# A change to a kernel

A Trainium2 kernel in Tile. Each change is traced through the code before it is run; then its result is given, and at the end why.

## The inputs

From the reference program:

~~~python
kernel_name = 'mk_conv_attn_hybrid_d2_conv_nhwc128_65abf6'
~~~

The reference program's inputs, by name, type and shape:

~~~text
x: float32 [16, 56, 56, 128]
L0_conv_w_qkv: float32 [128, 384]
L0_conv_pos_emb: float32 [13, 13]
L0_conv_w_out: float32 [128, 128]
L0_conv_b_out: float32 [128]
L1_attn_W: float32 [384, 128]
L1_attn_b: float32 [384]
L1_ffn_W: float32 [128, 128]
L1_ffn_V: float32 [128, 128]
L1_ffn_gamma: float32 [128]
L1_ffn_beta: float32 [128]
~~~

## The kernel

This version passes the check below. Parts that the changes do not touch are left out, as marked.

~~~python
import heapq
from contextlib import ExitStack
import concourse.bass as bass
import concourse.tile as tile
from concourse import mybir
from concourse.masks import make_identity, make_upper_triangular
from concourse._compat import with_exitstack
F32 = mybir.dt.float32
AF = mybir.ActivationFunctionType
ALU = mybir.AluOpType
AX = mybir.AxisListType
WS = 7
DISP = 3
NEG = -1e30
HEADS, HD = 4, 32
U_ORDER = (7, 0, 1, 2, 3, 4, 5, 6)
KB = 8
WARM = 16
TOL2 = 2.0 ** -38
class Buf:
    def __init__(self, tag):
        self.tag = tag
        self.place = None
class Step:
    def __init__(self, engine, cost, rank, emit, after, takes, drops, lag):
        self.engine, self.cost, self.rank, self.emit = engine, cost, rank, emit
        self.takes, self.drops, self.lag = takes, drops, lag
        self.tiles = False
        self.then = []
        self.missing = 0
        for a in after:
            if a is not None:
                a.then.append(self)
                self.missing += 1
class Plan:
    HOP = 0.06
    MARGIN = 0.12
    PASSES = 30
    AHEAD = 30.0
    SWITCH = 0.1
    NEAR = 3.0
    def __init__(self, bufs):
        self.bufs = dict(bufs)
        self.steps = []
    def step(self, engine, cost, rank, emit, after=(), takes=(), drops=(), lag=None):
        if isinstance(cost, tuple):
            cost, lag = cost
        lag = cost if lag is None else lag
        if engine not in ("PE", "SP"):
            lag += self.MARGIN
        s = Step(engine, cost, rank, emit, after, takes, drops, lag)
        s.n = len(self.steps)
        self.steps.append(s)
        return s
    def run(self, missing, then, rank, gate, begin=None, done=None):
        events, ready, busy, tiles = [], {}, {}, {}
        start = [None] * len(self.steps)
        n = 0
        def push(t, kind, s):
            nonlocal n
            n += 1
            heapq.heappush(events, (t, n, kind, s))
# ... lines 63 to 116 left out
    def forwards(self, rank):
# ... lines 118 to 123 left out
        def begin(s):
            takes = [d for d in s.takes if d not in where]
            if not all(left[d.tag] for d in takes):
                return False
            for d in takes:
                where[d], before = left[d.tag].pop(0)
                if before is not None:
                    behind.setdefault(s.n, []).extend(users[before])
            return True
        def done(s):
            for d in s.drops:
                count[d] -= 1
                if not count[d]:
                    left[d.tag].append((where[d], d))
        start, end = self.run(
            [s.missing for s in self.steps],
            [s.then for s in self.steps],
            rank,
            [0.0] * len(self.steps),
            begin,
            done,
        )
        if any(t is None for t in start):
            return None
        return start, end, where, behind
    def backwards(self, start, end, behind):
        then = [[] for _ in self.steps]
        missing = [len(s.then) for s in self.steps]
# ... lines 152 to 196 left out
):
    nc = tc.nc
    B, H, W, C = x.shape
    P = 128
    T = H * W
    CH = 2 * W
    NCH = T // CH
    CK = P
    G = 4
    GT = G * CK
    GROUPS = [(t0, [CK] * G) for t0 in range(0, T - GT + 1, GT)]
    GROUPS.append((T // GT * GT, [T % GT]))
    assert T % GT == CK // 2
    NG = len(GROUPS)
    assert H % NG == 0 and NCH % NG == 0
    SIDE = H + DISP
    NW = W // WS
    WT = WS * WS
    UT = NW * WT
    NU = H // WS
    const = ctx.enter_context(tc.tile_pool(name="const", bufs=1))
    dram = ctx.enter_context(
        tc.tile_pool(name="dram", bufs=1, space=bass.MemoryType.DRAM)
    )
    NJ = CH // KB
    NQ = B // 4
    Q4 = 4 * NCH
    PADQ = P - Q4
    x3_d = dram.tile([B * T + PADQ * CH, C], F32, name="x3_d")
    xs_d = dram.tile([NJ, P, B - 1, KB, NCH], F32, name="xs_d")
    hold = ctx.enter_context(tc.tile_pool(name="hold", bufs=1))
    xt_bufs = [hold.tile([P, NCH, C], F32, name=f"xt_buf{i}") for i in range(3)]
    xw_bufs = [hold.tile([P, NU, 512], F32, name=f"xw_buf{i}") for i in range(2)]
    oT_buf0 = hold.tile([P, NU, 512], F32, name="oT_buf0")
    spare = [hold.tile([P, NCH, C], F32, name=f"spare{i}") for i in range(2)]
    staged = hold.tile([P, CH, NCH], F32, name="staged")
    def group_tokens(g):
        return GROUPS[g][0], GROUPS[g][0] + sum(GROUPS[g][1])
    def chunks_of(g, xt):
        return xt[: GROUPS[g][1][0], G * g : G * g + len(GROUPS[g][1]), :]
    def whole_chunks(g, xt):
        return xt[:, G * g : G * g + len(GROUPS[g][1]), :]
    def tokens_of(g, image):
        t0, t1 = group_tokens(g)
        return image[t0:t1].rearrange("(k p) c -> p k c", p=GROUPS[g][1][0])
    def load_group(b, xt, g, engine):
        engine.dma_start(
            chunks_of(g, xt), tokens_of(g, x[b].rearrange("h w c -> (h w) c"))
        )
    def load_xs(to, m, first, last):
        nc.sync.dma_start(
            to.rearrange("p n c -> p (n c)").rearrange("p (b f) -> p b f", b=B)[
                :, first:last
            ],
            xs_d[m, :, first:last].rearrange("p b k n -> p b (k n)"),
        )
    def last_xs(to, m):
        part = to.rearrange("p n c -> p (n c)").rearrange(
            "p (b k n) -> p b k n", b=B, k=KB
        )[:, B - 1]
        nc.gpsimd.tensor_copy(part, staged[:, KB * m : KB * (m + 1), :])
    def flat(to):
        dims = " ".join("abc"[: len(to.shape) - 1])
        return to.rearrange(f"p {dims} -> p ({dims})")[:, 0 : NQ * KB * C]
    def load_x3(to, m, first, last):
        src = x3_d.rearrange("(q j) c -> q (j c)", j=CH)[
            :, KB * C * m : KB * C * (m + 1)
        ]
        at = src[Q4 * first : Q4 * (last - 1) + P]
        step = [[at.ap[0][0], P], [Q4 * at.ap[0][0], last - first], at.ap[1]]
        nc.sync.dma_start(
            flat(to).rearrange("p (g f) -> p g f", g=NQ)[:, first:last],
            bass.AP(tensor=at.tensor, offset=at.offset, ap=step),
        )
    ident = const.tile([P, P], F32, name="ident")
    make_identity(nc, ident)
    mhalf = const.tile([P, 1], F32, name="mhalf")
    nc.gpsimd.memset(mhalf, -0.5)
    mean_sb = const.tile([P, P], F32, name="mean_sb")
    nc.gpsimd.memset(mean_sb, 1.0 / C)
    pb_sb = const.tile([P, WT], F32, name="pb_sb")
# ... lines 278 to 280 left out
    def constant(name, shape, src, queue=nc.sync):
        to = const.tile(shape, F32, name=name)
        queue.dma_start(to, src)
        return to
# ... lines 285 to 295 left out
    causal_sb = const.tile([P, P], F32, name="causal_sb")
# ... lines 297 to 300 left out
    bqk_neg = const.tile([P, 2], F32, name="bqk_neg")
    bqk_one = const.tile([P, 2], F32, name="bqk_one")
    awc_sb = const.tile([P, 3 * P], F32, name="awc_sb")
    fwTc_sb = const.tile([P, P], F32, name="fwTc_sb")
    bst = const.tile([P, B * NG, 6], F32, name="bst")
    with ExitStack() as s1:
        keep = s1.enter_context(tc.tile_pool(name="keep", bufs=1))
        work = s1.enter_context(tc.tile_pool(name="work", bufs=2))
        small = s1.enter_context(tc.tile_pool(name="small", bufs=4))
        def bank(buf, p, *dims):
            n = 1
            for m in dims:
                n *= m
            v = banks[buf.place][:p, 0:n]
            return v.rearrange("p (a b) -> p a b", a=dims[0]) if len(dims) > 1 else v
        owned = {}
        def own(buf, *shape):
            key = buf.tag, buf.place
            if key not in owned:
                owned[key] = keep.tile(list(shape), F32, name=f"{buf.tag}_{buf.place}")
            return owned[key]
        NQ2 = 64 + WT
        psum = bass.MemoryType.PSUM
        ps = s1.enter_context(tc.tile_pool(name="ps", bufs=1, space=psum))
        BK = 512
        pairs = [ps.tile([P, 2, BK], F32, name=f"pair{i}") for i in range(2)]
        banks = [ps.tile([P, BK], F32, name=f"bank{i}") for i in range(3)]
        state_bank = ps.tile([P, C + 1], F32, name="state_bank")
# ... lines 329 to 331 left out
        for i in range(2):
            pb = keep.tile([P, 2, NW, 64], F32, name=f"p_buf{i}")
# ... lines 334 to 336 left out
        for i in range(2):
# ... lines 338 to 340 left out
            else:
                xb = keep.tile([P, NW, 64], F32, name=f"x_buf{i}")
# ... lines 343 to 345 left out
        for i in range(2):
            qb = keep.tile([P, UT], F32, name=f"q_buf{i}")
            q_bufs.append(qb)
        v_bufs = []
        for i in range(2):
            vb = keep.tile([P, G, C + 1], F32, name=f"v_buf{i}")
# ... lines 352 to 385 left out
        SLOT = 13.0
        LEAD = 2.6
        made = {}
        def with_bias():
            wm = wmask_sb.rearrange("p a w k -> p (a w) k")
            nc.vector.tensor_tensor(
                wm, wm, pb_sb.unsqueeze(1).to_broadcast([P, 2 * NW, WT]), ALU.add
            )
        def biases_qk():
            nc.vector.tensor_scalar(bqk_neg, bqk_sb, -1.0, None, ALU.mult)
            nc.vector.tensor_scalar(bqk_one, bqk_sb, 1.0, None, ALU.add)
        def centre(w, to, n, after):
            o, bc = {}, Buf("b")
            def means():
                o["pc"] = bank(bc, P, n)
                nc.tensor.matmul(o["pc"], mean_sb, w, start=True, stop=True)
            def less():
                nc.vector.tensor_tensor(to, w, o["pc"], ALU.subtract)
                nc.vector.tensor_scalar(to, to, float(C) ** 0.5, None, ALU.mult)
            s = plan.step("PE", 0.7, -1.0, means, [after], takes=[bc])
            return plan.step("DVE", 1.2, -1.0, less, [s], drops=[bc])
# ... lines 407 to 429 left out
                    def touch(g=g):
                        nc.gpsimd.memset(t["xt"][0:1, G * g, 0:1], 0.0)
# ... lines 432 to 436 left out
                def emit(g=g):
                    load_group(b, t["xt"], g, nc.sync)
# ... lines 439 to 452 left out
        def transpose_group(pt, xg):
            for cc in range(xg.shape[1]):
                nc.tensor.transpose(
                    pt[:, CK * cc : CK * (cc + 1)], xg[:, cc, :], ident
                )
        def part(g, full, mini):
            return full if g < NG - 1 else mini
        def held_by(steps, t0, t1):
            return steps[t0 // GT : (t1 - 1) // GT + 1]
        def image_rows(xw_buf):
            return flat(xw_bufs[xw_buf.place])[:, 0 : SIDE * SIDE].rearrange(
                "p (y c) -> p y c", y=SIDE
            )
        def turned(b, t, loaded, xw_buf, rank):
# ... lines 467 to 473 left out
                def turn(g=g, bt=bt):
                    t0, t1 = group_tokens(g)
                    xg = whole_chunks(g, t["xt"])
                    pt = bank(bt, P, CK * xg.shape[1])
                    o[g] = pt[:, 0 : t1 - t0]
                    transpose_group(pt, xg)
                def copy(g=g):
                    xw = image_rows(xw_buf)
                    t0, t1 = group_tokens(g)
                    at = t0
                    while at < t1:
                        y, c = divmod(at, W)
                        m = 0 if c else (t1 - at) // W
                        n = m * W if m else min(W - c, t1 - at)
                        src = o[g][:, at - t0 : at - t0 + n]
                        if m:
                            src = src.rearrange("p (y c) -> p y c", y=m)
                            nc.scalar.copy(xw[:, y : y + m, 0:W], src)
                        else:
                            nc.scalar.copy(xw[:, y, c : c + n], src)
                        at += n
# ... lines 495 to 512 left out
            R = H // NG
            for j in range(NG):
                def stat(j=j):
                    if o["st"] is None:
                        o["st"] = small.tile(
                            [P, NG, 6], F32, tag="gst", name=f"gst_{b}", bufs=2
                        )
                    rows = image_rows(xw_buf)[:, R * j : R * (j + 1), 0:W]
                    nc.vector.bn_stats(o["st"][:, j, :], rows)
# ... lines 522 to 533 left out
            def again():
                xw = image_rows(xw_buf)
                nc.gpsimd.tensor_copy(xw[:, 0:H, W:SIDE], xw[:, 0:H, 0:DISP])
                nc.gpsimd.tensor_copy(xw[:, H:SIDE, :], xw[:, 0:DISP, :])
            def mean():
                o["mv"] = small.tile([P, 2], F32, tag="mv", name=f"mv_{b}", bufs=2)
                nc.vector.bn_aggr(o["mv"], o["st"].rearrange("p g s -> p (g s)"))
            def group_mean():
                o["pg"] = bank(bg, P, 1)
                nc.tensor.matmul(o["pg"], gavg_sb, o["mv"][:, 0:1], start=True, stop=True)
            def spread():
                o["gm"] = small.tile([P, 1], F32, tag="gm", name=f"gm_{b}", bufs=2)
                nc.vector.tensor_copy(o["gm"], o["pg"])
                d = small.tile([P, 1], F32, tag="gd", name=f"gd_{b}", bufs=2)
                nc.vector.tensor_scalar(d, o["pg"], o["mv"][:, 0:1], None, ALU.subtract)
                o["q"] = small.tile([P, 1], F32, tag="gq", name=f"gq_{b}", bufs=2)
                nc.vector.tensor_scalar(
                    o["q"], d, d, o["mv"][:, 1:2], ALU.mult, ALU.add
                )
            def group_var():
                o["pv"] = bank(bv, P, 1)
                nc.tensor.matmul(o["pv"], gavg_sb, o["q"], start=True, stop=True)
            def eps():
                o["ve"] = small.tile([P, 1], F32, tag="gve", name=f"gve_{b}", bufs=2)
                nc.vector.tensor_scalar(o["ve"], o["pv"], 1e-5, None, ALU.add)
            def root():
                o["rs"] = small.tile([P, 1], F32, tag="grs", name=f"grs_{b}", bufs=2)
                nc.gpsimd.tensor_tensor(o["rs"], o["ve"], mhalf, ALU.pow)
            def weights():
                o["ws"] = work.tile([P, 3 * P], F32, tag="ws", name=f"ws_{b}")
                nc.scalar.activation(o["ws"], wqkv_sb, AF.Copy, scale=o["rs"])
            def shift():
                o["pb"] = bank(bb, P, 3)
                for i in range(3):
                    nc.tensor.matmul(
                        o["pb"][:, i : i + 1],
                        o["ws"][:, i * P : (i + 1) * P],
                        o["gm"],
                        start=True,
                        stop=True,
                    )
            def biases():
                bias = small.tile([P, 3], F32, tag="gbias", name=f"gbias_{b}", bufs=2)
                o["bias"] = bias
                nc.vector.tensor_scalar(
                    bias[:, 0:1], o["pb"][:, 0:1], -(HD**-0.5), None, ALU.mult
                )
                nc.vector.tensor_scalar(
                    bias[:, 1:3], o["pb"][:, 1:3], -1.0, None, ALU.mult
                )
            s = plan.step("DVE", (0.26, 0.35), rk, mean, stats)
            s = plan.step("PE", (0.15, 0.29), rk, group_mean, [s], takes=[bg])
            s = plan.step("DVE", (0.49, 0.57), rk, spread, [s], drops=[bg])
            s = plan.step("PE", (0.16, 0.32), rk, group_var, [s], takes=[bv])
            s = plan.step("DVE", (0.06, 0.15), rk, eps, [s], drops=[bv])
            s = plan.step("POOL", (0.52, 0.55), rk, root, [s])
            ws = plan.step("ACT", (0.52, 0.62), rk, weights, [s])
            s = plan.step("PE", (0.59, 0.73), rk, shift, [ws], takes=[bb])
            s = plan.step("DVE", (0.14, 0.22), rk, biases, [s], drops=[bb])
            ag = plan.step("POOL", (0.70, 0.74), rk, again, copies)
            return o, turns, [*copies, ag], [ws, s]
        def row_parts(u):
            y0 = WS * u + DISP
            if y0 + WS <= H:
                return ((0, y0, WS),)
            return ((0, y0, H - y0), (H - y0, 0, WS - (H - y0)))
        last_turn = [None, None]
        last_score = [None, None]
        last_value = [None, None]
        def window_row(b, u, i, o, t, taken, normed, xw_buf, oT_buf, rank):
            n = f"{b}_{u}"
            d = {}
            bq, bk, bv = Buf("b"), Buf("b"), Buf("b")
            kT, v, s, pT = Buf("kT"), Buf("v"), Buf("s"), Buf("pT")
            asc, apt, apa = Buf("a"), Buf("a"), Buf("a")
            qT = q_bufs[i % 2]
            pr = p_bufs[i % 2]
            nb = 2 * NW
            def gather_windows():
                y = DISP + WS * u
                d["xk"] = x_bufs[i % 2]
                nc.vector.tensor_copy(
                    d["xk"][:, :, 0:WT].rearrange("p w (i j) -> p w i j", i=WS),
                    image_rows(xw_buf)[:, y : y + WS, DISP:SIDE].rearrange(
                        "p i (w j) -> p w i j", w=NW
                    ),
                )
            def proj(j, key, buf):
                xk = d["xk"][:, :, 0:WT]
                d[key] = bank(buf, P, NW, WT)
                nc.tensor.matmul(
                    d[key], o["ws"][:, j * P : (j + 1) * P], xk, start=True, stop=True
                )
            def q_out():
                nc.scalar.activation(
                    qT,
                    d["pq"].rearrange("p w k -> p (w k)"),
                    AF.Identity,
                    bias=o["bias"][:, 0:1],
                    scale=HD**-0.5,
                )
            def k_out():
                d["kT"] = own(kT, P, UT)
                nc.scalar.activation(
                    d["kT"],
                    d["pk"].rearrange("p w k -> p (w k)"),
                    AF.Identity,
                    bias=o["bias"][:, 1:2],
                )
            def values():
                d["pv"] = bank(bv, P, NW // 2, P)
                for w2 in range(NW // 2):
                    nc.tensor.matmul(
                        d["pv"][:, w2, :],
                        d["xk"][:, 2 * w2 : 2 * w2 + 2, :].rearrange(
                            "p w k -> p (w k)"
                        ),
                        o["ws"][:, 2 * P : 3 * P],
                        start=True,
                        stop=True,
                    )
            def v_out():
                d["v"] = own(v, P, NW // 2, P)
                nc.scalar.copy(d["v"], d["pv"])
            def scores():
                sc = pairs[asc.place]
                d["sc"] = sc
                for w in range(NW):
                    for hh in range(2):
                        for hp in range(2):
                            r = HD * (2 * hp + hh)
                            nc.tensor.matmul(
                                sc[64 * hh : 64 * hh + WT, hp, w * WT : (w + 1) * WT],
                                qT[r : r + HD, w * WT : (w + 1) * WT],
                                d["kT"][r : r + HD, w * WT : (w + 1) * WT],
                                start=True,
                                stop=True,
                            )
            def masked():
                d["s"] = own(s, P, 2, NW, WT)
                mask = wmask_sb[:, 1 if u == NU - 1 else 0]
                nc.vector.tensor_tensor(
                    d["s"].rearrange("p h w k -> p h (w k)"),
                    d["sc"][:, :, 0:UT],
                    mask.rearrange("p w k -> p (w k)")
                    .unsqueeze(1)
                    .to_broadcast([P, 2, UT]),
                    ALU.add,
                )
                d["sf"] = d["s"].rearrange("p h w k -> p (h w) k")
            def maxima():
                d["mx"] = small.tile([P, nb], F32, tag="mx", name=f"mx_{n}")
                nc.vector.tensor_reduce(d["mx"], d["sf"], AX.X, ALU.max)
            def minus():
                nc.gpsimd.tensor_tensor(
                    d["sf"],
                    d["sf"],
                    d["mx"].unsqueeze(2).to_broadcast([P, nb, WT]),
                    ALU.subtract,
                )
            prf = pr.rearrange("p h w k -> p (h w) k")[:, :, 0:WT]
            def expo():
                nc.scalar.activation(prf, d["sf"], AF.Exp)
            def sums():
                d["sm"] = small.tile([P, nb], F32, tag="sm", name=f"sm_{n}")
                nc.vector.tensor_reduce(d["sm"], prf, AX.X, ALU.add)
                d["rc"] = small.tile([P, nb], F32, tag="rc", name=f"rc_{n}")
                nc.vector.reciprocal(d["rc"], d["sm"])
            def scaled():
                nc.gpsimd.tensor_tensor(
                    prf, prf, d["rc"].unsqueeze(2).to_broadcast([P, nb, WT]), ALU.mult
                )
            def turn():
                pt = pairs[apt.place].rearrange("p h (w q) -> p h w q", w=NW // 2)
                d["pt"] = pt
                for hp in range(2):
                    for w2 in range(NW // 2):
                        nc.tensor.transpose(
                            pt[:, hp, w2, 0:NQ2],
                            pr[0:NQ2, hp, 2 * w2 : 2 * w2 + 2, :].rearrange(
                                "p w k -> p (w k)"
                            ),
                            ident[0:NQ2, 0:NQ2],
                        )
            def turn_out():
                d["pT"] = own(pT, P, 2, NW // 2, P)
                nc.scalar.copy(d["pT"][..., 0:NQ2], d["pt"][..., 0:NQ2])
            def mix():
                pa = pairs[apa.place]
                d["pa"] = pa
                for w2 in range(NW // 2):
                    for h in range(HEADS):
                        for par in range(2):
                            a = 64 * par
                            nc.tensor.matmul(
                                pa[HD * h : HD * (h + 1), par, w2 * WT : (w2 + 1) * WT],
                                d["v"][a : a + WT, w2, HD * h : HD * (h + 1)],
                                d["pT"][
                                    a : a + WT, h // 2, w2, 64 * (h % 2) : 64 * (h % 2) + WT
                                ],
                                start=True,
                                stop=True,
                            )
            def mix_out():
                if "oT" not in t:
                    t["oT"] = flat(oT_buf0)
                rows = t["oT"][:, DISP : DISP + T].rearrange(
                    "p (y w q j) -> p q w y j", y=H, w=NW // 2, q=2
                )
                first = t["oT"][:, 0:T].rearrange("p (y c) -> p y c", y=H)
                last = NW // 2 - 1
                for par in range(2):
                    src = d["pa"][:, par, 0 : UT // 2].rearrange(
                        "p (w i j) -> p w i j", w=NW // 2, i=WS
                    )
                    for i0, y0, m in row_parts(u):
                        at, ys = slice(i0, i0 + m), slice(y0, y0 + m)
                        pieces = [(rows[:, 0, :, ys], src[:, :, at])]
                        if par:
                            cut = WS - DISP
                            pieces = [
                                (rows[:, 1, 0:last, ys], src[:, 0:last, at]),
                                (rows[:, 1, last, ys, 0:cut], src[:, last, at, 0:cut]),
                                (first[:, ys, 0:DISP], src[:, last, at, cut:WS]),
                            ]
                        for to, piece in pieces:
                            nc.scalar.activation(
                                to, piece, AF.Identity, bias=o["bias"][:, 2:3]
                            )
            st = plan.step
            xk = st("DVE", (0.27, 0.37), rank, gather_windows, [*taken, last_value[i % 2]], drops=[xw_buf])
            pq = st("PE", (0.67, 0.83), rank, lambda: proj(0, "pq", bq), [xk, *normed, last_score[i % 2]], takes=[bq])
            q = st("ACT", (0.48, 0.59), rank, q_out, [pq], drops=[bq])
            pk = st("PE", (0.67, 0.83), rank, lambda: proj(1, "pk", bk), [pq], takes=[bk])
            k = st("ACT", (0.48, 0.59), rank, k_out, [pk], takes=[kT], drops=[bk])
            pv = st("PE", (0.89, 1.06), rank, values, [pk], takes=[bv])
            last_value[i % 2] = pv
            vo = st("ACT", (0.48, 0.59), rank, v_out, [pv], takes=[v], drops=[bv])
            sc = st("PE", (0.88, 0.95), rank, scores, [q, k, last_turn[i % 2]], takes=[asc], drops=[kT])
            last_score[i % 2] = sc
            m = st("DVE", (0.88, 0.97), rank, masked, [sc, None if b else made["mask"]], takes=[s], drops=[asc])
            m = st("DVE", (0.87, 0.96), rank, maxima, [m])
            m = st("POOL", (1.47, 1.51), rank, minus, [m])
            e = st("ACT", (0.77, 0.88), rank, expo, [m], drops=[s])
            m = st("DVE", (1.17, 1.26), rank, sums, [e])
            m = st("POOL", (1.48, 1.52), rank, scaled, [m])
            tu = st("PE", (0.77, 0.94), rank, turn, [m], takes=[apt])
            last_turn[i % 2] = tu
            tu = st("ACT", (0.81, 0.92), rank, turn_out, [tu], takes=[pT], drops=[apt])
            mi = st("PE", (0.74, 0.81), rank, mix, [tu, vo], takes=[apa], drops=[pT, v])
            sc.tiles = mi.tiles = True
            cost = (0.91, 1.04) if u < NU - 1 else (1.47, 1.65)
            return st("ACT", cost, rank, mix_out, [mi], takes=[oT_buf], drops=[apa])
        last_pd = [[], []]
        chain = {"state": None, "kept": None, "buf": None, "project": None, "turn": None}
        def layer_scale(t, g, d, key, rank, after, drops=()):
            n = f"{key}{t['b']}_{g}"
            xg = chunks_of(g, t["xt"])
            np, nk, _ = xg.shape
            def stats():
                st6 = small.tile([P, G, 6], F32, tag="lst", name=f"lst_{n}")
                d["st"] = st6[:np, :nk]
                for cc in range(nk):
                    nc.vector.bn_stats(d["st"][:, cc, :], xg[:, cc, :])
            def join():
                s6 = d["st"].rearrange("p c s -> p s c")
                dm = small.tile([P, G], F32, tag="ld", name=f"ld_{n}")[:np, :nk]
                v = small.tile([P, G], F32, tag="lv", name=f"lv_{n}")[:np, :nk]
                nc.gpsimd.tensor_tensor(dm, s6[:, 1], s6[:, 4], ALU.subtract)
                nc.gpsimd.tensor_tensor(v, s6[:, 2], s6[:, 5], ALU.add)
                nc.gpsimd.tensor_tensor(dm, dm, dm, ALU.mult)
                nc.gpsimd.tensor_scalar(dm, dm, C / 4.0, C * 1e-5, ALU.mult, ALU.add)
                nc.gpsimd.tensor_tensor(v, v, dm, ALU.add)
                rs = small.tile([P, G], F32, tag="lrs", name=f"lrs_{n}")
                d["rs"] = rs[:np, :nk]
                nc.gpsimd.tensor_tensor(
                    d["rs"], v, mhalf[:np].to_broadcast([np, nk]), ALU.pow
                )
            def scale():
                d["xn"] = own(xn, P, G, C)[:, :nk]
                nc.gpsimd.tensor_tensor(
                    d["xn"][:np],
                    xg,
                    d["rs"].unsqueeze(2).to_broadcast([np, nk, C]),
                    ALU.mult,
                )
            def turn():
                pt = bank(bt, P, nk * CK)
                d["pt"] = pt[:, 0 : nk * np]
                transpose_group(pt, d["xn"])
            xn, bt = Buf("xn"), Buf("b")
            s = plan.step("DVE", part(g, (0.78, 0.87), (0.20, 0.28)), rank, stats, after)
            s = plan.step("POOL", part(g, (2.13, 2.17), (1.61, 1.64)), rank, join, [s])
            sc = plan.step(
                "POOL",
                part(g, (1.01, 1.05), (0.36, 0.40)),
                rank,
                scale,
                [s],
                takes=[xn],
                drops=drops,
            )
            s = plan.step(
                "PE",
                part(g, (0.44, 0.60), (0.11, 0.28)),
                rank,
                turn,
                [sc],
                takes=[bt],
                drops=[xn],
            )
            return s, bt, sc
        def store(b, g, t, done, xt_buf, rank):
            def emit():
                nc.sync.dma_start(
                    tokens_of(g, x3_d[T * b : T * (b + 1)]), chunks_of(g, t["xt"])
                )
            stored.setdefault(b, []).append(
                plan.step(
                    "SP",
                    part(g, 2.0, 0.7),
                    rank,
                    emit,
# ... lines 857 to 861 left out
        def token_group(b, g, i, t, turned_x, rows_done, oT_buf, xt_buf, rank):
# ... lines 863 to 870 left out
            def plus_bias():
                nc.gpsimd.tensor_tensor(
                    xg,
                    xg,
                    bout_sb[:np].unsqueeze(1).to_broadcast([np, nk, C]),
                    ALU.add,
                )
            def project():
                po = bank(bo, P, nk, C)
                d["po"] = po[:np]
                for cc in range(nk):
                    nc.tensor.matmul(
                        po[:, cc, :],
                        t["oT"][:, t0 + CK * cc : t0 + CK * (cc + 1)],
                        wout_sb,
                        start=True,
                        stop=True,
                    )
            def plus_attention():
                nc.vector.tensor_tensor(xg, d["po"], xg, ALU.add)
            bo = Buf("b")
            s0 = st("POOL", part(g, (1.23, 1.27), (0.40, 0.45)), rank - SLOT, plus_bias, [turned_x, None if b else issued])
            s1 = st(
                "PE",
                part(g, (0.89, 1.05), (0.22, 0.38)),
                rank,
                project,
# ... lines 898 to 901 left out
            chain["project"] = s1
            s = st("DVE", part(g, (0.61, 0.69), (0.20, 0.28)), rank, plus_attention, [s0, s1], drops=[bo])
            s, bt, scaled = layer_scale(t, g, d, "a", rank, [s])
            def x_out():
                d["xnT"] = own(xnT, P, GT)
                nc.scalar.copy(d["xnT"][:, :nt], d["pt"])
            xnT = Buf("xnT")
            xo = st("ACT", part(g, (0.47, 0.58), (0.11, 0.22)), rank, x_out, [s], takes=[xnT], drops=[bt])
            def feature(j):
                key = f"f{j}"
                bp, r, f = Buf("b"), Buf("r"), Buf(key)
                def proj():
                    d[f"p{j}"] = bank(bp, P, nt)
                    nc.tensor.matmul(
                        d[f"p{j}"],
                        awc_sb[:, j * P : (j + 1) * P],
                        d["xnT"][:, :nt],
                        start=True,
                        stop=True,
                    )
                def relu():
                    d[f"r{j}"] = own(r, P, GT)[:, :nt]
                    nc.scalar.activation(
                        d[f"r{j}"],
                        d[f"p{j}"],
                        AF.Relu,
                        bias=bqk_neg[:, j : j + 1],
                        scale=-1.0,
                    )
                def expo():
                    nc.scalar.activation(d[f"r{j}"], d[f"r{j}"], AF.Exp, scale=-1.0)
                def larger():
                    d[key] = own(f, P, GT)
                    nc.vector.scalar_tensor_tensor(
                        d[key][:, :nt],
                        d[f"p{j}"],
                        bqk_one[:, j : j + 1],
                        d[f"r{j}"],
                        ALU.add,
                        ALU.max,
                    )
                p = st("PE", part(g, (0.86, 1.02), (0.17, 0.33)), rank, proj, [xo, *first], takes=[bp], drops=[xnT])
                s = st("ACT", part(g, (0.58, 0.69), (0.22, 0.31)), rank, relu, [p], takes=[r])
                s = st("ACT", part(g, (0.53, 0.63), (0.16, 0.26)), rank, expo, [s])
# ... lines 946 to 949 left out
            def chunk(f, cc):
                return f[:, CK * cc : CK * (cc + 1)]
            def values():
                pv = bank(bv, P, nk, C)
                d["pv"] = pv[:np]
                for cc in range(nk):
                    nc.tensor.matmul(
                        pv[:, cc, :],
                        chunk(d["xnT"], cc),
                        awc_sb[:, 2 * P : 3 * P],
                        start=True,
                        stop=True,
                    )
            def v_out():
                nc.vector.tensor_tensor(
                    v1[:np, :nk, 0:C],
                    d["pv"],
                    bv_sb[:np].unsqueeze(1).to_broadcast([np, nk, C]),
                    ALU.add,
                )
# ... lines 970 to 972 left out
            def turn_k():
                d["pk"] = bank(bk, P, nk, C)
                for cc in range(nk):
                    nc.tensor.transpose(d["pk"][:, cc, :], chunk(d["f1"], cc), ident)
            def k_out():
                d["k"] = own(k, P, G, C)
                nc.scalar.copy(d["k"], d["pk"])
# ... lines 980 to 983 left out
            def products():
                d["pA"] = bank(bA, P, nk, np)
                for cc in range(nk):
                    nc.tensor.matmul(
                        d["pA"][:, cc, :],
                        chunk(d["f1"], cc),
                        chunk(d["f0"], cc)[:, :np],
                        start=True,
                        stop=True,
                    )
            def A_out():
                d["A"] = own(A, P, G, CK)[:, :nk]
                nc.vector.tensor_tensor(
                    d["A"][:, :, :np],
                    d["pA"],
                    causal_sb[:, :np].unsqueeze(1).to_broadcast([P, nk, np]),
                    ALU.mult,
                )
# ... lines 1002 to 1004 left out
            def attend(cc):
                c = G * g + cc
                if cc == 0:
                    d["pn"] = pairs[apn.place]
                to = d["pn"][:, cc // 2, (C + 1) * (cc % 2) : (C + 1) * (cc % 2 + 1)]
                if c > 0:
                    nc.tensor.matmul(
                        to, chunk(d["f0"], cc), t["states"][c], start=True, stop=False
                    )
                nc.tensor.matmul(
                    to, d["A"][:, cc, :], v1[:, cc, :], start=c == 0, stop=True
                )
            def gather(cc):
                c = G * g + cc
                if c == 0:
                    t["pd"] = state_bank
                nc.tensor.matmul(
                    t["pd"],
                    d["k"][:, cc, :],
                    v1[:, cc, :],
                    start=c == 0,
                    stop=True,
                    skip_group_check=True,
                )
            def copy_state(cc, buf):
                c = G * g + cc
                state = own(buf, P, C + 1)
                nc.scalar.copy(state, t["pd"])
                t.setdefault("states", {})[c + 1] = state
            pns, gt = [], None
            for cc in range(nk):
                takes = [apn] if cc == 0 else []
                drops = [bfq, A]
                if chain["buf"]:
                    drops.append(chain["buf"])
                pn = st(
                    "PE",
                    (0.44, 0.61),
                    rank,
                    lambda cc=cc: attend(cc),
                    [Ao, vo, chain["state"], pns[-1] if pns else None],
                    takes=takes,
                    drops=drops,
                )
                pns.append(pn)
                if g == NG - 1:
                    chain["state"] = chain["buf"] = None
                    continue
                gt = st(
                    "PE",
                    (0.22, 0.39),
                    rank,
# ... lines 1057 to 1059 left out
                )
                chain["buf"] = Buf("state")
                chain["state"] = chain["kept"] = st(
                    "ACT",
# ... lines 1064 to 1070 left out
            def divisors():
                na, ni = max(nk // 2, 1), min(nk, 2)
                pn4 = d["pn"][:np, 0:na, 0 : ni * (C + 1)].rearrange(
                    "p a (i c) -> p a i c", i=ni
                )
                d["pn4"] = pn4
                den = small.tile([P, 2, 2], F32, tag="den", name=f"den_{n}")
                den = den[:np, 0:na, 0:ni]
                nc.vector.tensor_scalar(den, pn4[:, :, :, C], 1e-6, None, ALU.add)
                rd = small.tile([P, 2, 2], F32, tag="rd", name=f"rd_{n}")
                d["rd"] = rd[:np, 0:na, 0:ni]
                nc.vector.reciprocal(d["rd"], den)
            def update():
                for cc in range(nk):
                    nc.vector.scalar_tensor_tensor(
                        xg[:, cc, :],
                        d["pn4"][:, cc // 2, cc % 2, 0:C],
                        d["rd"][:, cc // 2, cc % 2 : cc % 2 + 1],
                        xg[:, cc, :],
                        ALU.mult,
                        ALU.add,
                    )
            s = st("DVE", (0.29, 0.37), rank, divisors, pns)
            up = st("DVE", part(g, (1.04, 1.12), (0.26, 0.34)), rank, update, [s, scaled], drops=[apn])
            store(b, g, t, up, xt_buf, rank)
            s, bt, scaled = layer_scale(t, g, df, "f", rank, [up], [xt_buf])
            def xf_out():
                d["xfT"] = own(xfT, P, GT)[:, :nt]
                nc.scalar.copy(d["xfT"], df["pt"])
            def whole():
                d["pw"] = bank(bw, P, nt)
                nc.tensor.matmul(d["pw"], fwTc_sb, d["xfT"], start=True, stop=True)
            def xs_out():
                if "xsT" not in t:
                    t["xsT"] = staged
                at = t0
                while at < t1:
                    n, j = divmod(at, CH)
                    m = 0 if j else (t1 - at) // CH
                    size = m * CH if m else min(CH - j, t1 - at)
                    src = d["pw"][:, at - t0 : at - t0 + size]
                    if m:
                        to = t["xsT"][:, :, n : n + m]
                        src = src.rearrange("p (n j) -> p j n", n=m)
                    else:
                        to = t["xsT"][:, j : j + size, n]
                    nc.scalar.copy(to, src)
                    at += size
            bw, xfT = Buf("b"), Buf("xfT")
            s = st("ACT", part(g, (0.47, 0.58), (0.11, 0.22)), rank, xf_out, [s], takes=[xfT], drops=[bt])
            s = st("PE", part(g, (0.86, 1.02), (0.17, 0.33)), rank, whole, [s], takes=[bw], drops=[xfT])
            xs = st(
                "ACT",
                part(g, (0.64, 0.85), (0.11, 0.28)),
                rank,
                xs_out,
                [s],
                takes=[t["xs_buf"]],
                drops=[bw, t["xs_buf"]],
            )
            return up, xs, s1
        def store_inputs(b, t, done, rank):
            def emit():
                nc.sync.dma_start(
                    xs_d[:, :, b].rearrange("m p k n -> p m (k n)"),
                    t["xsT"].rearrange("p (m k) n -> p m (k n)", k=KB),
                )
            return plan.step(
                "SP", 5.8, rank, emit, done, drops=[t["xs_buf"]], lag=10.0
            )
        bss = []
        most = (B - 1) / B
        bma = const.tile([P, 2], F32, name="bma")
        def most_stats():
            n = (B - 1) * NG
            nc.vector.bn_aggr(bma, bst[:, 0:n].rearrange("p g s -> p (g s)"))
            nc.vector.tensor_scalar(
                bma[:, 1:2], bma[:, 1:2], most, 1e-5, ALU.mult, ALU.add
            )
        stored, xs_stored, turns = {}, [], None
        for b in range(B):
            base = SLOT * NU * b
            t, xt_bs, loaded = load(b, base - 2 * SLOT * NU, turns)
            t["b"] = b
            t["xs_buf"] = Buf("xsT")
            oT_buf, xw_buf = Buf("oT"), Buf("xw")
            o, turns, taken, normed = turned(b, t, loaded, xw_buf, base - SLOT * 7.0)
            rows = {}
# ... lines 1159 to 1162 left out
            ups, xss, projects = [], [], []
            for g in range(NG):
                t0, t1 = group_tokens(g)
                need = {(y - DISP) % H // WS for y in range(t0 // W, (t1 - 1) // W + 1)}
                up, xs, pj = token_group(
                    b,
                    g,
                    b * NG + g,
                    t,
                    turns[g],
                    [rows[u] for u in need],
                    oT_buf,
                    xt_bs[g],
                    base + SLOT * (LEAD + NU * min(t0 / T, (NG - 2) / (NG - 1))),
                )
                ups.append(up)
                projects.append(pj)
                xss.append(xs)
            R = NCH // NG
            for j in range(NG):
                def batch_stats(b=b, j=j, t=t):
                    nc.vector.bn_stats(
                        bst[:, b * NG + j, :], t["xsT"][:, :, R * j : R * (j + 1)]
                    )
                bss.append(
                    plan.step(
                        "DVE",
                        (0.55, 0.63),
                        base + SLOT * (LEAD + NU * j / NG),
                        batch_stats,
                        held_by(xss, R * CH * j, R * CH * (j + 1)),
                        drops=[t["xs_buf"]],
                    )
                )
            end = base + SLOT * (NU + LEAD + 1.4)
            if b < B - 1:
                xs_stored.append(store_inputs(b, t, xss, end))
            if b == B - 2:
                plan.step("DVE", 3.3, end, most_stats, list(bss))
        ahead = {"xs": {}, "x3": {}}
        M1, M2 = NJ - 2, NJ - 1
        def fetch(kind, m, first, last, after, tag=None):
            def emit():
                if tag is not None and tag[:2] == "xt":
                    ahead[kind][m] = xt_bufs[int(tag[2:])]
                elif tag is not None:
                    ahead[kind][m] = {
                        "spare": spare,
                        "xw": xw_bufs,
                        "oT": [oT_buf0],
                    }[tag][takes[0].place]
                (load_xs if kind == "xs" else load_x3)(ahead[kind][m], m, first, last)
            if tag is None:
                takes = []
            elif tag[:2] == "xt":
                takes = [Buf(f"xt{NG * int(tag[2:]) + g}") for g in range(NG)]
            else:
                takes = [Buf(tag)]
            return plan.step("SP", 0.6, end, emit, after, takes=takes, lag=8.0)
        def x3_until(b):
            return [s for c in range(b) for s in stored[c]]
        def xs_until(b):
            return xs_stored[:b]
# ... lines 1226 to 1231 left out
        before = [s for b in range(B - 3, B) for s in loads[b]]
# ... lines 1233 to 1245 left out
        def sigmoid_table():
            nc.scalar.activation(early, mhalf, AF.Sigmoid)
        early = const.tile([P, 1], F32, name="early")
# ... lines 1249 to 1251 left out
        bmb = const.tile([P, 2], F32, name="bmb")
        nc.vector.bn_aggr(bmb, bst[:, (B - 1) * NG :].rearrange("p g s -> p (g s)"))
        bd = const.tile([P, 1], F32, name="bd")
        nc.vector.tensor_tensor(bd, bmb[:, 0:1], bma[:, 0:1], ALU.subtract)
        bvar = const.tile([P, 1], F32, name="bvar")
# ... lines 1257 to 1259 left out
        bq = const.tile([P, 1], F32, name="bq")
        nc.vector.scalar_tensor_tensor(bq, bd, most / B, bd, ALU.mult, ALU.mult)
        bsc = const.tile([P, 1], F32, name="bsc")
        nc.vector.tensor_tensor(bsc, bq, bvar, ALU.add)
        nc.gpsimd.tensor_tensor(bsc, bsc, mhalf, ALU.pow)
        bmean = const.tile([P, 1], F32, name="bmean")
# ... lines 1266 to 1269 left out
        bsh = const.tile([P, 1], F32, name="bsh")
        nc.vector.tensor_tensor(bsh, bmean, bsc, ALU.mult)
        nc.vector.tensor_tensor(bsh, beta_sb, bsh, ALU.subtract)
    SEG = NCH
    GB = B // 2
# ... lines 1275 to 1278 left out
    with ExitStack() as s2:
        rin = s2.enter_context(tc.tile_pool(name="rin", bufs=1))
        ryo = s2.enter_context(tc.tile_pool(name="ryo", bufs=2))
        y0 = rin.tile([P, B, SEG], F32, name="y0")
        yend = rin.tile([P, B, SEG], F32, name="yend")
        nc.gpsimd.memset(y0, 0.0)
        psum = bass.MemoryType.PSUM
        ps_s = s2.enter_context(tc.tile_pool(name="ps_s", bufs=1, space=psum))
        ps_o = s2.enter_context(tc.tile_pool(name="ps_o", bufs=2, space=psum))
        z_bufs = [
            ps_s.tile([P, 2, GB, SEG], F32, name=f"z_buf{i}") for i in range(6)
# ... lines 1290 to 1303 left out
        xs_ring.append(rin.tile([P, NCH, C], F32, name="xs_ring"))
# ... lines 1305 to 1307 left out
        def xs_of(m):
            to = ahead["xs"][m] if m >= NJ - 2 else xs_ring[m % NX]
            return to.rearrange("p n c -> p (n c)").rearrange(
                "p (b k n) -> p b k n", b=B, k=KB
            )
        def x3_of(m):
            return flat(x3_ring[m % N3]).rearrange("p (g k c) -> p g k c", g=NQ, k=KB)[:Q4]
        def inputs(pair):
            m, k, ns, slot, _ = pair
            for g in range(2):
                nc.vector.tensor_scalar(
                    z_bufs[3 * g + slot][:, :, :, 0:ns],
                    xs_of(m)[:, GB * g : GB * (g + 1), k : k + 2, 0:ns].rearrange(
                        "p b k s -> p k b s"
                    ),
                    bsc,
                    None,
                    ALU.mult,
                )
        def step(z, y_prev, y):
            if y_prev is not None:
                nc.tensor.matmul(
                    z, fvT_sb, y_prev, start=False, stop=True, skip_group_check=True
                )
            nc.scalar.activation(y, z, AF.Sigmoid, bias=bsh)
        def segments(n, prev):
# ... lines 1334 to 1341 left out
            def load_inputs(m):
                if m not in ahead["xs"] or n != "a" and m < NJ - 2:
                    load_xs(xs_ring[m % NX], m, 0, B - 1)
                    last_xs(xs_ring[m % NX], m)
            def load_layer(m):
                first = NQ - 1 if n == "a" and m in ahead["x3"] else 0
                load_x3(x3_ring[m % N3], m, first, NQ)
            blocks = {}
            def turned_half(at, h):
                m, k = at
                y, _ = blocks[at]
                if h == 0:
                    blocks["po"] = ps_o.tile([Q4, NQ, C], F32, tag="o", name=f"pot_{n}{m}_{k}")
                for q in range(NQ // 2 * h, NQ // 2 * (h + 1)):
                    nc.tensor.transpose(
                        blocks["po"][:, q, :],
                        y[:, 4 * q : 4 * (q + 1), :].rearrange("p b s -> p (b s)"),
                        ident,
                    )
# ... lines 1361 to 1381 left out
            for p, (m, k0, ns, slot, warming) in enumerate(pairs):
                if not warming:
                    y = ryo.tile([P, 2, B, SEG], F32, tag="y", name=f"y_{n}_{p}")
                    if k0 == 0:
                        o = ryo.tile([Q4, NQ, KB, C], F32, tag="o", name=f"o_{n}_{m}")
                    for i in range(2):
                        blocks[m, k0 + i] = y[:, i], o
                for i in range(2):
                    k = k0 + i
                    for g in range(2):
# ... lines 1392 to 1396 left out
                        else:
                            yw = ryo.tile(
# ... lines 1399 to 1423 left out
        d = rin.tile([P, B, SEG - 1], F32, name="seam")
# ... lines 1425 to 1429 left out
        cnt = rin.tile([P, 1], F32, name="seam_count")
        nc.vector.tensor_reduce(cnt, d, AX.XY, ALU.add)
        ones = rin.tile([P, 1], F32, name="ones")
        nc.vector.memset(ones, 1.0)
        pc = ps_o.tile([1, 1], F32, tag="o", name="pc")
        nc.tensor.matmul(pc, cnt, ones, start=True, stop=True)
        bad = rin.tile([1, 1], mybir.dt.int32, name="bad")
# ... lines 1437 to 1486 left out
def _program(arrays):
    import concourse.bacc as bacc
    nc = bacc.Bacc("TRN2", target_bir_lowering=False, num_devices=1)
    args = [
        nc.dram_tensor(n, a.shape, mybir.dt.from_np(a.dtype), kind="ExternalInput").ap()
        for n, a in arrays.items()
    ]
    shape = arrays["in_x_dram"].shape
    args.append(nc.dram_tensor("out_0_dram", shape, F32, kind="ExternalOutput").ap())
    with tile.TileContext(nc) as tc:
        tile_conv_attn_hybrid(tc, *args)
    return nc
def kernel(**inputs):
    from concourse.bass_utils import run_bass_kernel_spmd as run
    arrays = _arrays(inputs)
    r = run(_program(arrays), [arrays], core_ids=[0])
    return r.results[0]["out_0_dram"]
~~~

## The check

Each version is built for the chip and then run in the instruction-level simulator with its race detector on. The run must end, and the outputs must be finite and agree with the reference within bounds. A version can fail by a data race, a semaphore race, a deadlock, NaN or inf, wrong values, a read of memory that it has not written, or a refusal by the build. The simulator fills memory that was never written with NaN and refuses most reads of bytes that still belong to an earlier tile. Tile gives a tile its slot at its first write; tiles of one tag take their slots in the order in which the code first writes them, while other ready work may be reordered; a deadlock over slots is found when the kernel is built.

## Change 1, to the kernel above

~~~diff
--- before.py
+++ after.py
@@ -662,8 +662,9 @@
                     for hh in range(2):
                         for hp in range(2):
                             r = HD * (2 * hp + hh)
+                            a = 64 * ((hh + w) % 2)
                             nc.tensor.matmul(
-                                sc[64 * hh : 64 * hh + WT, hp, w * WT : (w + 1) * WT],
+                                sc[a : a + WT, hp, w * WT : (w + 1) * WT],
                                 qT[r : r + HD, w * WT : (w + 1) * WT],
                                 d["kT"][r : r + HD, w * WT : (w + 1) * WT],
                                 start=True,
@@ -725,12 +726,11 @@
                     for h in range(HEADS):
                         for par in range(2):
                             a = 64 * par
+                            q = 64 * ((h + par) % 2)
                             nc.tensor.matmul(
                                 pa[HD * h : HD * (h + 1), par, w2 * WT : (w2 + 1) * WT],
                                 d["v"][a : a + WT, w2, HD * h : HD * (h + 1)],
-                                d["pT"][
-                                    a : a + WT, h // 2, w2, 64 * (h % 2) : 64 * (h % 2) + WT
-                                ],
+                                d["pT"][a : a + WT, h // 2, w2, q : q + WT],
                                 start=True,
                                 stop=True,
                             )
@@ -769,7 +769,7 @@
             pv = st("PE", (0.89, 1.06), rank, values, [pk], takes=[bv])
             last_value[i % 2] = pv
             vo = st("ACT", (0.48, 0.59), rank, v_out, [pv], takes=[v], drops=[bv])
-            sc = st("PE", (0.88, 0.95), rank, scores, [q, k, last_turn[i % 2]], takes=[asc], drops=[kT])
+            sc = st("PE", (0.74, 0.81), rank, scores, [q, k, last_turn[i % 2]], takes=[asc], drops=[kT])
             last_score[i % 2] = sc
             m = st("DVE", (0.88, 0.97), rank, masked, [sc, None if b else made["mask"]], takes=[s], drops=[asc])
             m = st("DVE", (0.87, 0.96), rank, maxima, [m])
~~~

### Trace

1. The diff, hunk by hunk.
 - `scores`: adds `a = 64 * ((hh + w) % 2)`. The output rows of `sc = pairs[asc.place]` move from `64 * hh` to `a`; bank `hp`, columns `w * WT` and operand rows `r` stay.
 - `mix`: adds `q = 64 * ((h + par) % 2)`. The columns read from `d["pT"]` move from `64 * (h % 2)` to `q`; outputs and `d["v"]` stay.
 - The `sc` step: cost `(0.88, 0.95)` becomes `(0.74, 0.81)`; `takes`, `drops` and `after` are unchanged.

2. Shapes. `T % GT == CK // 2` and H a multiple of WS fit H = W = 56, giving T = 3136 = 6·512 + 64, NG = 7, NW = 8 and UT = 392. A window group is 392 fp32, or 1568 bytes, inside a 2048-byte bank. `pairs[i]` is `[P, 2, 512]`, so `hp` selects one of two whole banks.

3. Does each head still meet its own probabilities? Window w = 2·w2 + par, so w % 2 = par.
 - Head h = 2·hp + hh has h % 2 = hh, so `scores` puts it at half (hh + par) % 2.
 - `turn` transposes `pr[0:113, hp, 2*w2:2*w2+2, :]`. Output rows become 64·par + key, and columns 64·half + query.
 - `mix` reads column `64 * ((h + par) % 2)`, which is that half.
 - First, w=0, h=1: half 1, q=64. Middle, w=3, h=2: half 1, par=1, q=64. Last, w=7, h=3: half 0, q=0.
 The algebra agrees on every trip.

4. Does the swapped half meet the right mask? `masked` broadcasts one `[P, UT]` mask over both `hp`. A bias that varied over four heads would need an `hp` dimension, and `pb_sb` is only `[P, WT]`. The two halves thus appear to hold the same rows, although the fill of `pb_sb` and `wmask_sb` is left out. The maxima, sums and reciprocals are per partition, `hp` and window, so they follow the swap.

5. Are any bytes newly unwritten? Per window and `hp`, hh = 0 and 1 still cover both rows 0–48 and 64–112. The set of written elements is unchanged, and `turn_out` copies columns 0–112, which cover `q : q + 49` for q = 0 and 64.

6. Operand legality: K rows start at 0, 32, 64 or 96, and output partitions at 0 or 64. Both are allowed tile starts, so the row tile is r and the column tile is a. The `mix` operand starts stay at 0 or 64, with matching K ranges.

7. Which row tiles write each bank and partition half? Before the change, bank `hp`, half 0 receives only r = 64·hp, and half 1 only r = 64·hp + 32: one row tile for each bank × quadrant. Afterwards, for bank 0 in loop order:
 - w=0: (hh0) r=0 → rows 0–48; (hh1) r=32 → rows 64–112.
 - w=1: (hh0) r=0 → rows 64–112; (hh1) r=32 → rows 0–48.
 - w=7: the same as w=1.
 Bank 1 does likewise with r = 64 and 96. Rows 64–112 of bank 0 are thus written by row tile 32 and, two matmuls later, by row tile 0. Only the r=96 matmul into bank 1 lies between them.

8. Does anything order those two writes? They are in one `scores` emission on TensorE, with disjoint columns (0–48 and 49–97) and no other engine between. Tile gives two TensorE instructions queue order alone, which does not suffice across row tiles. The Trainium skill's PSUM page states that different row tiles must not access one bank at the same time and that software must synchronise them; its measurements show `PSUM_COLLISION` for one bank × quadrant. Its TensorE page has matmuls on different row groups starting about 4 ns apart. In-order completion does not separate the streaming writes: each has 49 columns, far more than 4.

9. Does `mix` share this? Its row tile is `64 * par` and its bank is `par`, so each row tile keeps its own bank; the new `q` moves only a read. That place closes.

10. The cost change: `Plan` uses it to order steps and assign buffers. The bodies of `run`, `backwards` and `forwards` are partly left out. The printed `takes`, `drops` and `after` still tie each reuse to earlier users, so no fault is shown here.

11. Weighing: the head permutation and coverage hold. The fault is in `scores`, where two row tiles write one bank × quadrant with nothing between them, from the first window row onward on every schedule. The forecast is a PSUM bank conflict reported as a data race. The remaining doubt is whether the detector models row-tile concurrency within TensorE.

Verdict before the run: it fails with a data race (chance of passing: 30 in 100).

### Result

The version failed with a data race.

~~~text
PsumBankConflict: PSUM bank conflict (core 0): PE WRITE(pair0_140) and the earlier PE WRITE(pair0_140) both use PSUM bank 0, partitions 64-95, and nothing orders them: the earlier instruction is PE instruction #38 and engine PE is only synchronized with PE instructions through #33. PSUM collision: two Tensor Engine matmuls from different row tiles (stationary operands at SBUF partitions 32 and 0, tiling mode 32x64) write the same PSUM bank quadrant (partitions 64-112 and 64-112) without ordering. The PE array runs different row tiles of one tiling mode concurrently; on trn2 this is NRT error 1004 (PSUM_COLLISION) at 4 or more fp32 columns per matmul and silently wrong sums at 1-2 columns.
Prior Instruction I-266 :  PE Matmult out=[dt.float32@pair0_140_set+65536:[[1024, 49], [1, 49]]] in=[dt.float32@kT_0_258_set+12544:[[392, 32], [1, 49]], dt.float32@q_buf0_155_set+12544:[[392, 32], [1, 49]]] start_tensor_calc=True stop_tensor_calc=True tile_size=(32, 64) tile_position=(32, 64) 
Current Instruction I-268 :  PE Matmult out=[dt.float32@pair0_140_set+65585:[[1024, 49], [1, 49]]] in=[dt.float32@kT_0_258_set+49:[[392, 32], [1, 49]], dt.float32@q_buf0_155_set+49:[[392, 32], [1, 49]]] start_tensor_calc=True stop_tensor_calc=True tile_size=(32, 64) tile_position=(0, 64) 
~~~

## Trying a fix

Steps 7 and 8 found this fault. I-266 is the w=0, hh=1, hp=0 matmul from row tile 32 and I-268 the w=1, hh=0, hp=0 matmul from row tile 0, both on `pair0_140`, partitions 64-112. A repair must put another engine's access between even and odd windows.

~~~diff
--- before.py
+++ after.py
@@ -656,8 +656,8 @@
                 d["v"] = own(v, P, NW // 2, P)
                 nc.scalar.copy(d["v"], d["pv"])
-            def scores():
+            def scores(par):
                 sc = pairs[asc.place]
                 d["sc"] = sc
-                for w in range(NW):
+                for w in range(par, NW, 2):
                     for hh in range(2):
                         for hp in range(2):
@@ -671,15 +671,16 @@
                                 stop=True,
                             )
-            def masked():
+            def masked(par):
                 d["s"] = own(s, P, 2, NW, WT)
                 mask = wmask_sb[:, 1 if u == NU - 1 else 0]
-                nc.vector.tensor_tensor(
-                    d["s"].rearrange("p h w k -> p h (w k)"),
-                    d["sc"][:, :, 0:UT],
-                    mask.rearrange("p w k -> p (w k)")
-                    .unsqueeze(1)
-                    .to_broadcast([P, 2, UT]),
-                    ALU.add,
-                )
+                for hp in range(2):
+                    nc.vector.tensor_tensor(
+                        d["s"][:, hp].rearrange("p (w q) k -> p w q k", q=2)[:, :, par],
+                        d["sc"][:, hp, 0:UT].rearrange(
+                            "p (w q k) -> p w q k", q=2, k=WT
+                        )[:, :, par],
+                        mask.rearrange("p (w q) k -> p w q k", q=2)[:, :, par],
+                        ALU.add,
+                    )
                 d["sf"] = d["s"].rearrange("p h w k -> p (h w) k")
             def maxima():
@@ -770,7 +771,9 @@
             last_value[i % 2] = pv
             vo = st("ACT", (0.48, 0.59), rank, v_out, [pv], takes=[v], drops=[bv])
-            sc = st("PE", (0.74, 0.81), rank, scores, [q, k, last_turn[i % 2]], takes=[asc], drops=[kT])
+            even = st("PE", (0.37, 0.44), rank, lambda: scores(0), [q, k, last_turn[i % 2]], takes=[asc])
+            m = st("DVE", (0.56, 0.65), rank, lambda: masked(0), [even, None if b else made["mask"]], takes=[s])
+            sc = st("PE", (0.37, 0.44), rank, lambda: scores(1), [m], drops=[kT])
             last_score[i % 2] = sc
-            m = st("DVE", (0.88, 0.97), rank, masked, [sc, None if b else made["mask"]], takes=[s], drops=[asc])
+            m = st("DVE", (0.56, 0.65), rank, lambda: masked(1), [sc], drops=[asc])
             m = st("DVE", (0.87, 0.96), rank, maxima, [m])
             m = st("POOL", (1.47, 1.51), rank, minus, [m])
@@ -782,5 +785,5 @@
             tu = st("ACT", (0.81, 0.92), rank, turn_out, [tu], takes=[pT], drops=[apt])
             mi = st("PE", (0.74, 0.81), rank, mix, [tu, vo], takes=[apa], drops=[pT, v])
-            sc.tiles = mi.tiles = True
+            even.tiles = sc.tiles = mi.tiles = True
             cost = (0.91, 1.04) if u < NU - 1 else (1.47, 1.65)
             return st("ACT", cost, rank, mix_out, [mi], takes=[oT_buf], drops=[apa])
~~~

Within one parity each bank half has one row tile. The vector reads of the even windows wait for their matmuls, and Tile makes the odd matmuls wait for those reads, since it serialises two engines on one bank even at disjoint columns. The two `masked` halves cover every element, and `asc`, `s` and `kT` are released after their last use. The remaining risk is the left-out planning code, which now handles two more steps per window row. Chance of passing: 83 in 100.

The patched version passed the check.

The run confirms that the patch cures the fault and keeps the alternating halves; it was not run on a chip. It gives up the overlap of even and odd windows: odd matmuls wait for the even windows' mask adds, now four instructions where one served. The step costs are estimates. "A repair must put another engine's access between even and odd windows" is too strong: one row tile per bank half would also do.

## Why change 1 failed

The rule is in the Trainium skill's PSUM page: two TensorE writes from different row tiles of one tiling mode into one PSUM bank × quadrant collide unless software orders them, disjoint columns or not. Before the change, the output half `64 * hh` and bank `hp` gave each bank half a single r.

A chip would likely be harmed: the message gives error 1004 at 4 or more fp32 columns, and these have 49. Not run on a chip.

The trace in hindsight. The forecast was right, and by the real cause; steps 7 and 8 decided it. Recounted: 392 fp32 is 1568 bytes; the last trip w=7, h=3 gives half 0 and q=0; GT is 512 and 3136 is 6·512 + 64. H = 56 in step 2 is in the printed shape of `x`, and the message's row step of 392 confirms UT. The first result settles step 11's doubt: the checker does model row tiles running together. The patched version keeps the swapped halves and the new `q`, and it passes the whole check: its outputs agree with the reference and the race detector reports nothing. That bears out step 3's algebra, step 4's reading of the mask, which had rested on left-out fills, and step 9's clearance of `mix`.

To carry over. When a change alters which stationary rows write which bank or partitions of PSUM, list the stationary start partition for every bank and quadrant across consecutive trips; two different row tiles of one tiling mode there need ordering even if their columns are disjoint.
